# Group-norm statistics scratch moved into spare PSUM columns, with the per-image measuring and statistics steps rescheduled

A Trainium2 kernel in raw Bass, reviewed for correctness before it was run.

## The reference

~~~python
import numpy as np
import jax
import jax.numpy as jnp
def _softmax(x, axis=-1):
    return jax.nn.softmax(x, axis=axis)
def _gelu(x):
    return jax.nn.gelu(x, approximate=True)
def _silu(x):
    return jax.nn.silu(x)
def _sigmoid(x):
    return jax.nn.sigmoid(x)
def _layernorm(x, axis=-1, eps=1e-5):
    m = jnp.mean(x, axis=axis, keepdims=True)
    v = jnp.var(x, axis=axis, keepdims=True)
    return (x - m) / jnp.sqrt(v + eps)
def _scatter_add(tgt, idx, src, axis=0):
    return tgt.at[idx].add(src)
def _segment_sum(src, seg, n):
    return jax.ops.segment_sum(src, seg, n)
kernel_name = 'mk_conv_preact_d1_conv_nchw256_efd0a5'
def setup_inputs(seed: int = 0):
    np.random.seed(seed)
    _w = jnp.asarray
    def _rec_inputs():
        import jax
        import jax.numpy as jnp
        _gk = jax.random.key(seed)
        x = -0.0003957 + 1 * jax.random.normal(jax.random.fold_in(_gk, 1), (16, 256, 56, 56), jnp.float32)
        return x
    x = _rec_inputs()
    def _L0_conv_setup():
        import jax, jax.numpy as jnp
        import numpy as np
        OFFSETS8 = ((0, 1), (0, -1), (1, 0), (-1, 0), (1, 1), (1, -1), (-1, 1), (-1, -1))
        DIRS = 8
        key = jax.random.key(seed)
        k1, k2, k3, k4 = jax.random.split(key, 4)
        B, C, H, W = (16, 256, 56, 56)
        x = jax.random.normal(k1, (B, C, H, W), dtype=jnp.float32)
        dw_weight = jax.random.normal(k2, (C, 1, 3, 3), dtype=jnp.float32) * 0.1
        pw_weight = jax.random.normal(k3, (DIRS * C, C), dtype=jnp.float32) * 0.05
        pw_bias = jax.random.normal(k4, (DIRS * C,), dtype=jnp.float32) * 0.01
        return {'x': x, 'dw_weight': dw_weight, 'pw_weight': pw_weight, 'pw_bias': pw_bias}
    _L0_conv_all = _L0_conv_setup()
    _L0_conv_in = {k: v for k, v in _L0_conv_all.items() if k in ('dw_weight', 'pw_weight', 'pw_bias', )}
    del _L0_conv_all
    return {
        "x": x,
        "L0_conv_dw_weight": _L0_conv_in["dw_weight"],
        "L0_conv_pw_weight": _L0_conv_in["pw_weight"],
        "L0_conv_pw_bias": _L0_conv_in["pw_bias"],
    }
def reference(x, L0_conv_dw_weight, L0_conv_pw_weight, L0_conv_pw_bias):
    import jax
    import jax.numpy as jnp
    def _L0_conv_ref(x, dw_weight, pw_weight, pw_bias):
        import jax, jax.numpy as jnp
        import numpy as np
        OFFSETS8 = ((0, 1), (0, -1), (1, 0), (-1, 0), (1, 1), (1, -1), (-1, 1), (-1, -1))
        DIRS = 8
        B, C, H, W = x.shape
        h = jax.lax.conv_general_dilated(x, dw_weight, window_strides=(1, 1), padding=((1, 1), (1, 1)), dimension_numbers=('NCHW', 'OIHW', 'NCHW'), feature_group_count=C)
        h = jax.nn.gelu(h, approximate=False)
        maps = jnp.einsum('bchw,oc->bohw', h, pw_weight) + pw_bias[None, :, None, None]
        maps = maps.reshape(B, DIRS, C, H, W)
        out = jnp.zeros_like(x)
        for i, (dx, dy) in enumerate(OFFSETS8):
            diff = jnp.roll(x, shift=(dy, dx), axis=(-2, -1)) - x
            out = out + maps[:, i] * diff
        return out
    def _gn(v, G=32, eps=1e-5):
        B_, C_, H_, W_ = v.shape
        g = v.reshape(B_, G, C_ // G, H_, W_)
        m = jnp.mean(g, axis=(2, 3, 4), keepdims=True)
        s = jnp.var(g, axis=(2, 3, 4), keepdims=True)
        return ((g - m) / jnp.sqrt(s + eps)).reshape(v.shape)
    def _ln_c(v, eps=1e-6):
        m = jnp.mean(v, axis=1, keepdims=True)
        s = jnp.var(v, axis=1, keepdims=True)
        return (v - m) / jnp.sqrt(s + eps)
    def _ln_t(v, eps=1e-5):
        m = jnp.mean(v, axis=-1, keepdims=True)
        s = jnp.var(v, axis=-1, keepdims=True)
        return (v - m) / jnp.sqrt(s + eps)
    def _to_tokens(v):
        B_, C_, H_, W_ = v.shape
        return v.reshape(B_, C_, H_ * W_).transpose(0, 2, 1)
    def _from_tokens(t, like):
        B_, C_, H_, W_ = like.shape
        return t.transpose(0, 2, 1).reshape(B_, C_, H_, W_)
    x = x + _L0_conv_ref(_gn(x), L0_conv_dw_weight, L0_conv_pw_weight, L0_conv_pw_bias)
    return x
_drawn_inputs = setup_inputs
def setup_inputs(seed=0):
    import zlib
    import numpy as np
    out = dict(_drawn_inputs(seed))
    spreads = {}
    factors = {}
    for name, (base, spread) in spreads.items():
        noise = np.random.default_rng([zlib.crc32(name.encode()), seed]).standard_normal(out[name].shape)
        drawn = base * np.exp(spread * noise) if base else spread * noise
        out[name] = jnp.asarray(drawn.astype(out[name].dtype))
    for name, factor in factors.items():
        out[name] = (out[name] * factor).astype(out[name].dtype)
    return out
~~~

## The kernel before

This version passed the check below.

~~~python
import concourse.bass as bass
from concourse import mybir
from contextlib import ExitStack
import itertools
def preact_directional_conv(nc, x, pw_t, pw_b, dw, out):
    F32, F32R = mybir.dt.float32, mybir.dt.float32r
    ALU, ACT, AX = mybir.AluOpType, mybir.ActivationFunctionType, mybir.AxisListType
    P = 128
    B, C, H, W = x.shape
    HALVES = C // P
    DIRS = 8
    ROWS = 8
    TILES = H // ROWS
    PX = ROWS * W
    HP, WP = H + 2, W + 2
    TR = ROWS + 2
    PLANE = HP * WP
    GROUP = 8
    EPS = 1e-5
    STEPS = 2 * TILES
    BODIES = B // 2
    BANK = 512
    SLICES = 2
    SROWS = H // SLICES
    UP, DOWN, NEG = 0, 4, slice(1, 4)
    PAIRS = ((1, 5), (2, 6), (3, 7), (0, 4))
    GX_ROW = (1, 0, 2)
    NP = len(PAIRS)
    UNITS = HALVES * NP
    TAPS = 9
    CENTER = TAPS // 2
    TAPS_DVE = tuple(t for t in range(TAPS) if t != CENTER)
    NT = len(TAPS_DVE)
    CSTEPS = TILES
    SINGLE = CSTEPS - 1
    XROWS = 2 * TR
    H_SLOT = (0, 1, 2, 3, 0, 1, 2, 3, 1, 0, 2, 1, 3, 2)
    H_SLOTS = 4
    FIELD_AT = (0, 1, 2, 0, 1, 2, 0, 2, 0, 1, 2, 0, 1, 2)
    FIELD_FRESH = (0, 3, 6, 7, 8, 11)
    GXR, GXW = 3 * ROWS + 2, W + 1
    GYR, GYW = 3 * ROWS + 1, W
    assert len(FIELD_AT) == STEPS == len(H_SLOT)
    UNITS_BODY = STEPS * UNITS
    MAP_GROUPS = 3
    CONV_BANK = 2 * MAP_GROUPS
    GROUPS = [q % MAP_GROUPS for q in range(UNITS_BODY - 4)] + [0, 1, 0, 2]
    assert (UNITS_BODY - 4) % MAP_GROUPS == 0
    def last_user(q):
        p = q - 1
        while GROUPS[p % UNITS_BODY] != GROUPS[q]:
            p -= 1
        return p
    x_src = x.rearrange("b (g p) h w -> b g p h w", p=P)
    out_dst = out.rearrange("b (g p) h w -> b p g (h w)", p=P)
    x_all, out_all = x.rearrange("b c h w -> b c (h w)"), out.rearrange("b c h w -> b c (h w)")
    ctx = ExitStack()
    with ctx:
        def sb(name, shape, dt=F32):
            return ctx.enter_context(nc.sbuf_tensor(name, shape, dt))
        def sem(name):
            return ctx.enter_context(nc.semaphore(name))
        def window(base, dims):
            return bass.AP(base.tensor, base.offset, [list(base.ap[0])] + [list(d) for d in dims])
        xpad_t = [sb(f"xpad{i}", [P, HALVES * PLANE]) for i in range(2)]
        xpad = [t[:].rearrange("p (g r c) -> p g r c", g=HALVES, c=WP) for t in xpad_t]
        xn = [sb(f"xn{i}", [P, XROWS, WP]) for i in range(2)]
        hid = sb("hid", [P, 2, PX])
        hhi = sb("hhi", [P, H_SLOTS, 2, PX], F32R)
        hlo = sb("hlo", [P, H_SLOTS, 2, PX], F32R)
        PAIR_SUMS = HALVES * 2 * 2 * PX
        sums_t = sb("acc", [P, 2 * PAIR_SUMS + PAIR_SUMS // 2])
        acc = [sums_t[:, i * PAIR_SUMS:(i + 1) * PAIR_SUMS].rearrange("p (g s t x) -> p g s t x", g=HALVES, s=2, t=2)
               for i in range(2)]
        acc.append(sums_t[:, 2 * PAIR_SUMS:].rearrange("p (g s t x) -> p g s t x", g=HALVES, s=2, t=1))
        products = sb("products", [P, 5, 2, PX])
        GX_ALL = HALVES * GXR * GXW
        fields = sb("fields", [P, GX_ALL + HALVES * GYR * GYW])
        gx = fields[:, 0:GX_ALL].rearrange("p (g r c) -> p g r c", g=HALVES, c=GXW)
        gy = fields[:, GX_ALL:].rearrange("p (g r c) -> p g r c", g=HALVES, c=GYW)
        first = sums_t[:, 0:HALVES * H * W]
        first = first.rearrange("p (g c r w) -> p g c r w", g=HALVES, c=SLICES, w=W)
        w_raw = xpad_t[1][:, 0:HALVES * DIRS * C].rearrange("p (k m) -> p k m", k=HALVES)
        w_hi = sb("w_hi", [P, HALVES, DIRS * C], F32R)
        w_lo = sb("w_lo", [P, HALVES, DIRS * C], F32R)
        dw_f = sb("dw_f", [P, HALVES, 9])
        pb_f = sb("pb_f", [P, HALVES, DIRS])
        zeros = sb("zeros", [P, 2, WP])
        neg_half = sb("neg_half", [P, HALVES])
        squares_out = sb("squares_out", [P, SROWS, W], mybir.dt.bfloat16)
        part_sums = sb("part_sums", [P, HALVES, SLICES])
        part_neg = sb("part_neg", [P, HALVES, SLICES])
        part_sq = sb("part_sq", [P, HALVES, SLICES])
        part_var = sb("part_var", [P, HALVES, SLICES])
        moments = sb("moments", [P, 32])
        mom_t = sb("mom_t", [P, 32])
        sums = sb("sums", [P, 4])
        mean_t = sb("mean_t", [P, 32])
        dev_t = sb("dev_t", [P, 32])
        devs_t = sb("devs_t", [P, 32])
        mean_b = sb("mean_b", [P, 32])
        devs_b = sb("devs_b", [P, 32])
        var_eps = sb("var_eps", [P, HALVES])
        rstd = [sb(f"rstd{i}", [P, HALVES]) for i in range(2)]
        shift = [sb(f"shift{i}", [P, HALVES]) for i in range(2)]
        bias = [sb(f"bias{i}", [P, HALVES, DIRS]) for i in range(2)]
        psum = ctx.enter_context(nc.psum_tensor("psum", [P, 8, BANK], F32))
        def rows_of(par, g, c):
            return xpad[par][:, g, 1 + c * SROWS:1 + (c + 1) * SROWS, 1:W + 1]
        def conv_of(n, c):
            b = 2 if isinstance(n, int) and c == 1 else CONV_BANK
            return psum[:, b:b + 2, 0:PX]
        def maps(q):
            b = 2 * GROUPS[q % UNITS_BODY]
            return psum[:, b:b + 2, 0:PX]
        def unit_map(u, side):
            k, g = divmod(u, HALVES)
            return PAIRS[k][side], g
        def step_of(c):
            ip, s = (c // CSTEPS) % 2, c % CSTEPS
            return ip, s, s % 2, 2 * (s // 2)
        def place_of(n):
            b, t = divmod(n, TILES)
            if t == TILES - 1:
                return b, 2, b, t, 1
            k = b * TPAIRS + t // 2
            return b, k % 2, k // 2, t - t % 2, 2
        def sums_of(n):
            return acc[place_of(n)[1]][:, :, :, n % TILES - place_of(n)[3], :]
        def h_part(h, t, nl, kk):
            base = nl - t
            if t == TILES - 1:
                return h[:, H_SLOT[base + SINGLE], kk, :]
            return h[:, H_SLOT[base + 2 * (t // 2) + kk], t % 2, :]
        weights_in = sem("weights_in")
        small_in = sem("small_in")
        first_in = [[sem(f"first_in{g}{c}") for c in range(SLICES)] for g in range(HALVES)]
        x_in = [[sem(f"x_in{i}{g}") for g in range(HALVES)] for i in range(2)]
        laid = [sem(f"laid{i}") for i in range(2)]
        left_sent = [sem(f"left_sent{i}") for i in range(2)]
        all_sent = [sem(f"all_sent{i}") for i in range(3)]
        consts = sem("consts")
        pb_sum = sem("pb_sum")
        w_sum = sem("w_sum")
        w_hi_s = sem("w_hi_s")
        w_lo_s = sem("w_lo_s")
        first_s = sem("first_s")
        measure = sem("measure")
        stat = sem("stat")
        scales = sem("scales")
        wraps = sem("wraps")
        field_s = sem("field_s")
        xn_s = sem("xn_s")
        start_s = sem("start_s")
        tap_s = sem("tap_s")
        gelu_s = sem("gelu_s")
        hhi_s = sem("hhi_s")
        hlo_s = sem("hlo_s")
        maps_s = sem("maps_s")
        biased_s = sem("biased_s")
        scaled_s = sem("scaled_s")
        prod_s = sem("prod_s")
        added_s = sem("added_s")
        sends = sem("sends")
        fold_s = sem("fold_s")
        last_x = sem("last_x")
        final_s = sem("final_s")
        last_sent = [sem(f"last_sent{g}") for g in range(HALVES)]
        ADDS = NP - 1
        PROD0, ADD0 = UNITS, ADDS
        TPAIRS = TILES // 2
        HALF_STEPS = 2 * SLICES + 2
        MEASURES = HALVES * HALF_STEPS
        STAT = 10
        SCALES = 3
        CONSTS = 5
        PB_SUMS = 5
        FIRST = SLICES + 2 + 2 * (SLICES - 1)
        XN_OF = tuple(2 * HALVES - 1 if s == SINGLE else 2 if s < 2 else 1 for s in range(CSTEPS))
        START_OF = tuple(HALVES if s == SINGLE else 1 for s in range(CSTEPS))
        TAPS_OF = tuple(HALVES * NT if s == SINGLE else NT for s in range(CSTEPS))
        def upto(table, b0, c):
            return b0 * sum(table) + ((c // CSTEPS) * sum(table) + sum(table[:c % CSTEPS]))
        GELU_AT, START_AT, HHI_AT, NORM_AT = 0, 1, 2, 7
        WRAP_AT = (4, 3)
        MEASURE_AT = ((0, 3), (0, 4), (0, 5), (0, 6), (1, 3), (1, 4), (1, 5), (1, 6), (2, 2), (2, 3), (2, 4), (2, 5))
        STATS_TILE, SCALES_TILE = 2, 3
        assert len(MEASURE_AT) == MEASURES
        block = ctx.enter_context(nc.Block())
        def run(body):
            for i in range(BODIES):
                body(i * STEPS, i * 2, i == BODIES - 1)
        @block.sync
        def _(sp):
            def load_image(b, par):
                for g in range(HALVES):
                    sp.dma_start(xpad[par][:, g, 1:H + 1, 1:W + 1], x_src[b, g]).then_inc(x_in[par][g], 16)
            for g in range(HALVES):
                for c in range(SLICES):
                    sp.dma_start(first[:, g, c], x_src[0, g, :, c * SROWS:(c + 1) * SROWS, :]).then_inc(
                        first_in[g][c], 16)
            sp.dma_start(dw_f[:], dw.rearrange("(g p) t -> p g t", p=P)).then_inc(small_in, 16)
            sp.dma_start(pb_f[:], pw_b).then_inc(small_in, 16)
            sp.dma_start(w_raw, pw_t.rearrange("(k p) m -> p k m", p=P)).then_inc(weights_in, 16)
            sp.wait_ge(w_lo_s, 1)
            load_image(1, 1)
            def body(n0, b0, last):
                for nl in range(STEPS):
                    t, par = nl % TILES, (nl // TILES) % 2
                    if t == 0:
                        sp.wait_ge(field_s, n0 * 2 + (2 * nl + 4))
                        sp.dma_start(out_all[b0 + par], x_all[b0 + par]).then_inc(laid[par], 16)
                    if t == TILES - 2 and not last:
                        sp.wait_ge(field_s, n0 * 2 + (2 * nl + 4))
                        load_image(b0 + par + 2, par)
            run(body)
            sp.wait_ge(laid[1], 16 * BODIES)
            for g in range(HALVES):
                sp.wait_ge(final_s, g + 1)
                sp.dma_start(out_dst[B - 1, :, g, (TILES - 1) * PX:TILES * PX],
                             products[:, g, 0, :]).then_inc(last_sent[g], 16)
            for g in range(HALVES):
                sp.wait_ge(last_sent[g], 16)
            for i in range(2):
                sp.wait_ge(all_sent[i], 16 * (B * TPAIRS // 2))
            sp.wait_ge(all_sent[2], 16 * (B - 1))
        @block.gpsimd
        def _(pool):
            nc.gpsimd.memset(neg_half[:], -0.5).then_inc(consts, 1)
            nc.gpsimd.memset(zeros[:], 0.0).then_inc(consts, 1)
            nc.gpsimd.memset(moments[:], 0.0).then_inc(consts, 1)
            for i in range(2):
                nc.gpsimd.memset(xn[i][:], 0.0).then_inc(consts, 1)
            pool.sem_inc(added_s, ADD0)
            pool.wait_ge(consts, CONSTS)
            for g in range(HALVES):
                for c in range(SLICES):
                    pool.wait_ge(first_in[g][c], 16)
                    nc.gpsimd.tensor_copy(rows_of(0, g, c), first[:, g, c]).then_inc(x_in[0][g], 16 // SLICES)
            def norm_scales(j, par):
                pool.wait_ge(stat, j * STAT + STAT)
                nc.gpsimd.tensor_tensor(rstd[par][:], var_eps[:], neg_half[:], ALU.pow).then_inc(scales, 1)
                pool.wait_ge(scales, j * SCALES + 1)
                nc.gpsimd.tensor_tensor(shift[par][:], mean_b[:, 0:3:2], rstd[par][:], ALU.mult).then_inc(scales, 1)
                nc.gpsimd.tensor_tensor(bias[par][:], pb_f[:], window(rstd[par][:], [[1, HALVES], [0, DIRS]]),
                                        ALU.mult).then_inc(scales, 1)
            def split_h(n, c):
                pool.wait_ge(hhi_s, n + (c + 1))
                slot = H_SLOT[c % STEPS]
                nc.gpsimd.tensor_tensor(hlo[:, slot], hid[:], hhi[:, slot].bitcast(F32),
                                        ALU.subtract).then_inc(hlo_s, 1)
            def differences(b0, nl, axis):
                t, ip = nl % TILES, (nl // TILES) % 2
                if t == 0 and axis == 0:
                    pool.wait_ge(wraps, b0 * 4 + (nl // TILES) * 4 + 4)
                lo = 0 if nl % STEPS in FIELD_FRESH else 1
                v, r, f = xpad[ip], t * ROWS, FIELD_AT[nl % STEPS] * ROWS
                if axis == 0:
                    nc.gpsimd.tensor_tensor(gx[:, :, f + 2 * lo:f + TR, :], v[:, :, r + 2 * lo:r + TR, 1:WP],
                                            v[:, :, r + 2 * lo:r + TR, 0:WP - 1],
                                            ALU.subtract).then_inc(field_s, 1)
                else:
                    nc.gpsimd.tensor_tensor(gy[:, :, f + lo:f + ROWS + 1, :], v[:, :, r + lo + 1:r + TR, 1:W + 1],
                                            v[:, :, r + lo:r + ROWS + 1, 1:W + 1],
                                            ALU.subtract).then_inc(field_s, 1)
            def add_pair(n0, nl, k):
                pool.wait_ge(prod_s, n0 * UNITS + (nl * UNITS + (k + 1) * HALVES + PROD0))
                if k > 1:
                    pool.wait_ge(added_s, n0 * ADDS + (nl * ADDS + k - 1 + ADD0))
                if k == 1:
                    a, p = sums_of(n0 + nl)[:, 1], products[:, 0]
                else:
                    a = sums_of(n0 + nl).rearrange("p g s x -> p (g s) x")
                    p = products[:, 2 * k - 3:2 * k - 1].rearrange("p g s x -> p (g s) x")
                nc.gpsimd.tensor_tensor(a, a, p, ALU.add).then_inc(added_s, 1)
            def send(n, sign, done):
                b, buf, used, t, width = place_of(n)
                pool.sem_inc(sends, 1)
                pool.dma_start(out_dst[b, :, :, t * PX:(t + width) * PX],
                               acc[buf][:, :, sign].rearrange("p g t x -> p g (t x)"),
                               accum_op=ALU.add).then_inc(done[buf], 16)
            def send_left(n):
                if n % TILES == 1:
                    pool.wait_ge(laid[n // TILES % 2], 16 * (n // TILES // 2 + 1))
                pool.wait_ge(added_s, (n + 1) * ADDS + ADD0)
                send(n, 0, left_sent)
            def send_right(n):
                b, buf, used, t, width = place_of(n)
                pool.wait_ge(left_sent[buf], 16 * (used + 1))
                send(n, 1, all_sent)
            def fold(n):
                pool.wait_ge(added_s, (n + 1) * ADDS + ADD0)
                a = sums_of(n)
                nc.gpsimd.tensor_tensor(a[:, :, 1], a[:, :, 1], a[:, :, 0], ALU.add).then_inc(fold_s, 1)
            def send_folded(n):
                pool.wait_ge(fold_s, n // TILES + 1)
                send(n, 1, all_sent)
            pool.wait_ge(pb_sum, PB_SUMS)
            norm_scales(0, 0)
            pool.wait_ge(w_hi_s, 1)
            nc.gpsimd.tensor_tensor(w_lo[:], w_raw, w_hi[:].bitcast(F32), ALU.subtract).then_inc(w_lo_s, 1)
            pool.wait_ge(first_s, FIRST)
            for axis in range(2):
                differences(0, 0, axis)
            split_h(0, 0)
            split_h(0, 1)
            def body(n0, b0, last):
                for nl in range(STEPS):
                    t, par = nl % TILES, nl // TILES
                    more = lambda k: not (last and nl + k >= STEPS)
                    n = n0 + nl
                    if more(1):
                        differences(b0, nl + 1, 0)
                    if t == 0 and n:
                        send_folded(n - 1)
                    elif t and t % 2 == 0:
                        send_left(n - 1)
                    if more(1):
                        differences(b0, nl + 1, 1)
                    if more(2):
                        split_h(n0, nl + 2)
                    if more(1):
                        add_pair(n0, nl, 1)
                    if t == SCALES_TILE and not (last and par):
                        norm_scales(b0 + par + 1, 1 - par)
                    if more(1):
                        add_pair(n0, nl, 2)
                    if t and t % 2 == 0:
                        send_right(n - 1)
                    if more(1):
                        add_pair(n0, nl, 3)
                        if t == TILES - 1:
                            fold(n)
            run(body)
        @block.scalar
        def _(act):
            def wrap(b, par):
                for g in range(HALVES):
                    act.wait_ge(x_in[par][g], (b - par) * 8 + 16)
                v = xpad[par]
                nc.scalar.copy(v[:, :, 1:H + 1, 0:1], v[:, :, 1:H + 1, W:W + 1]).then_inc(wraps, 1)
                nc.scalar.copy(v[:, :, 1:H + 1, W + 1:WP], v[:, :, 1:H + 1, 1:2]).then_inc(wraps, 1)
                act.wait_ge(wraps, b * 4 + 2)
                nc.scalar.copy(v[:, :, 0:1, :], v[:, :, H:H + 1, :]).then_inc(wraps, 1)
                nc.scalar.copy(v[:, :, H + 1:HP, :], v[:, :, 1:2, :]).then_inc(wraps, 1)
            def slice_sum(rows, g, c):
                nc.scalar.activation(squares_out[:], rows, ACT.Copy,
                                     accum_out=part_sums[:, g, c:c + 1]).then_inc(measure, 1)
            def minus_mean(g):
                nc.scalar.activation(part_neg[:, g, :], part_sums[:, g, :], ACT.Copy, scale=-1.0 / (H * W),
                                     accum_out=moments[:, 2 * g:2 * g + 1]).then_inc(measure, 1)
            def slice_squares(rows, g, c):
                nc.scalar.activation(squares_out[:], rows, ACT.Square, bias=moments[:, 2 * g:2 * g + 1],
                                     accum_out=part_sq[:, g, c:c + 1]).then_inc(measure, 1)
            def variance(g):
                nc.scalar.activation(part_var[:, g, :], part_sq[:, g, :], ACT.Copy, scale=1.0 / (H * W),
                                     accum_out=moments[:, 2 * g + 1:2 * g + 2]).then_inc(measure, 1)
            def measure_step(b, par, i):
                g, j = divmod(i, HALF_STEPS)
                if j == 0:
                    act.wait_ge(x_in[par][g], (b - par) * 8 + 16)
                if i:
                    act.wait_ge(measure, b * MEASURES + i)
                else:
                    act.wait_ge(stat, b * STAT)
                if j < SLICES:
                    slice_sum(rows_of(par, g, j), g, j)
                elif j == SLICES:
                    minus_mean(g)
                elif j <= 2 * SLICES:
                    slice_squares(rows_of(par, g, j - SLICES - 1), g, j - SLICES - 1)
                else:
                    variance(g)
            def measure_first():
                act.wait_ge(consts, CONSTS)
                for i in range(HALF_STEPS):
                    if i < SLICES:
                        act.wait_ge(first_in[0][i], 16)
                    if i:
                        act.wait_ge(measure, i)
                    if i < SLICES:
                        slice_sum(first[:, 0, i], 0, i)
                    elif i == SLICES:
                        minus_mean(0)
                    elif i <= 2 * SLICES:
                        slice_squares(first[:, 0, i - SLICES - 1], 0, i - SLICES - 1)
                    else:
                        variance(0)
                act.wait_ge(first_s, SLICES + 2)
                act.wait_ge(measure, HALF_STEPS)
                slice_squares(first[:, 1, SLICES - 1], 1, SLICES - 1)
                act.wait_ge(first_s, FIRST)
                act.wait_ge(measure, HALF_STEPS + 1)
                variance(1)
                act.sem_inc(measure, MEASURES - HALF_STEPS - 2)
            def normalise(b0, c):
                ip, s, g, t = step_of(c)
                to, v = xn[c % 2], xpad[ip]
                if s == 0:
                    act.wait_ge(scales, b0 * SCALES + ((c // CSTEPS) * SCALES + SCALES))
                if s == SINGLE:
                    t = TILES - 1
                    halves = to[:].rearrange("p (g r) c -> p g r c", g=HALVES)
                    nc.scalar.copy(halves[:, :, TR - 1:TR, :], zeros[:, :, None, :]).then_inc(xn_s, 1)
                    for g in range(HALVES):
                        nc.scalar.activation(
                            halves[:, g, 0:TR - 1, 1:W + 1], v[:, g, t * ROWS:t * ROWS + TR - 1, 1:W + 1],
                            ACT.Identity, bias=shift[ip][:, g:g + 1], scale=rstd[ip][:, g:g + 1]).then_inc(xn_s, 1)
                    return
                r0 = 0 if t else 1
                if t == 0:
                    nc.scalar.copy(to[:, 0:1, :], zeros[:, 0:1, :]).then_inc(xn_s, 1)
                nc.scalar.activation(
                    to[:, r0:TR + ROWS, 1:W + 1], v[:, g, t * ROWS + r0:t * ROWS + TR + ROWS, 1:W + 1],
                    ACT.Identity, bias=shift[ip][:, g:g + 1], scale=rstd[ip][:, g:g + 1]).then_inc(xn_s, 1)
            def start_conv(n0, b0, c):
                ip, s, g, t = step_of(c)
                conv = conv_of(n0, c)
                act.wait_ge(xn_s, upto(XN_OF, b0, c + 1))
                if c >= 2:
                    act.wait_ge(gelu_s, n0 + (c if c > 2 else 1))
                if s == SINGLE:
                    for g in range(HALVES):
                        nc.scalar.activation(conv[:, g, :].rearrange("p (r c) -> p r c", c=W),
                                             xn[c % 2][:, g * TR + 1:g * TR + 1 + ROWS, 1:1 + W], ACT.Copy,
                                             scale=dw_f[:, g, CENTER:CENTER + 1]).then_inc(start_s, 1)
                    return
                nc.scalar.activation(conv.rearrange("p a (r c) -> p a r c", c=W),
                                     xn[c % 2][:, 1:1 + 2 * ROWS, 1:1 + W].rearrange("p (a r) c -> p a r c", a=2),
                                     ACT.Copy, scale=dw_f[:, g, CENTER:CENTER + 1]).then_inc(start_s, 1)
            def gelu(n0, b0, c):
                act.wait_ge(tap_s, upto(TAPS_OF, b0, c + 1))
                if c:
                    act.wait_ge(hlo_s, n0 + c)
                nc.scalar.activation(hid[:], conv_of(n0, c), ACT.Gelu).then_inc(gelu_s, 1)
            def split_h_hi(n0, c):
                act.wait_ge(gelu_s, n0 + (c + 1))
                nc.scalar.copy(hhi[:, H_SLOT[c % STEPS]], hid[:]).then_inc(hhi_s, 1)
            def add_bias(n0, nl, u):
                ip, q = (nl // TILES) % 2, nl * UNITS + u
                for side in range(2):
                    d, g = unit_map(u, side)
                    act.wait_ge(maps_s, n0 * (2 * UNITS) + (2 * q + side + 1))
                    m = maps(q)[:, side, :]
                    nc.scalar.activation(m, m, ACT.Identity, bias=bias[ip][:, g, d:d + 1],
                                         scale=rstd[ip][:, g:g + 1]).then_inc(biased_s, 1)
            measure_first()
            wrap(0, 0)
            act.wait_ge(small_in, 32)
            for c in range(2):
                normalise(0, c)
                start_conv(0, 0, c)
            gelu(0, 0, 0)
            normalise(0, 2)
            start_conv(0, 0, 2)
            split_h_hi(0, 0)
            gelu(0, 0, 1)
            split_h_hi(0, 1)
            normalise(0, 3)
            def body(n0, b0, last):
                for nl in range(STEPS):
                    t, par = nl % TILES, nl // TILES
                    more = lambda k: not (last and nl + k >= STEPS)
                    for u in range(UNITS):
                        add_bias(n0, nl, u)
                        if (t, u) in MEASURE_AT and not (last and par):
                            measure_step(b0 + par + 1, 1 - par, MEASURE_AT.index((t, u)))
                        if u == GELU_AT and more(2):
                            gelu(n0, b0, nl + 2)
                        if u == START_AT and more(3):
                            start_conv(n0, b0, nl + 3)
                        if u == HHI_AT and more(2):
                            split_h_hi(n0, nl + 2)
                        if u == NORM_AT and more(4):
                            normalise(b0, nl + 4)
                        if (t, u) == WRAP_AT and not (last and par):
                            wrap(b0 + par + 1, 1 - par)
            run(body)
        @block.vector
        def _(dve):
            def group_stats(b):
                done = [0]
                def then(ins):
                    ins.then_inc(stat, 1)
                    done[0] += 1
                def wait():
                    dve.wait_ge(stat, b * STAT + done[0])
                by8 = lambda v: v.rearrange("p (a e) -> p a e", e=GROUP)
                wide = lambda v: window(v, [[1, 32 // GROUP], [0, GROUP]])
                dve.wait_ge(measure, b * MEASURES + MEASURES)
                then(nc.vector.transpose(mom_t[:], moments[:]))
                yield
                wait()
                then(nc.vector.reduce_sum(sums[:], by8(mom_t[:]), axis=AX.X))
                yield
                wait()
                then(nc.vector.tensor_scalar(by8(mean_t[:]), wide(sums[:]), 1.0 / GROUP, None, ALU.mult))
                yield
                wait()
                then(nc.vector.tensor_tensor(dev_t[:], mom_t[:], mean_t[:], ALU.subtract))
                yield
                wait()
                then(nc.vector.tensor_tensor(dev_t[:], dev_t[:], dev_t[:], ALU.mult))
                yield
                wait()
                then(nc.vector.reduce_sum(sums[:], by8(dev_t[:]), axis=AX.X))
                yield
                wait()
                then(nc.vector.tensor_scalar(by8(devs_t[:]), wide(sums[:]), 1.0 / GROUP, None, ALU.mult))
                yield
                wait()
                then(nc.vector.transpose(mean_b[:], mean_t[:]))
                yield
                then(nc.vector.transpose(devs_b[:], devs_t[:]))
                yield
                wait()
                then(nc.vector.scalar_tensor_tensor(var_eps[:], mean_b[:, 1:4:2], EPS, devs_b[:, 0:3:2],
                                                    ALU.add, ALU.add))
                yield
            def product(n0, nl, u, to):
                t, q = nl % TILES, nl * UNITS + u
                k, g = divmod(u, HALVES)
                r = FIELD_AT[nl] * ROWS
                if u == 0:
                    dve.wait_ge(field_s, n0 * 2 + (2 * nl + 2))
                if k < len(GX_ROW):
                    at = (g * GXR + r + GX_ROW[k]) * GXW
                    field = window(fields[:, at:at + 1], [[1, 2], [GXW, ROWS], [1, W]])
                else:
                    at = GX_ALL + (g * GYR + r) * GYW
                    field = window(fields[:, at:at + 1], [[GYW, 2], [GYW, ROWS], [1, W]])
                dve.wait_ge(biased_s, n0 * (2 * UNITS) + (2 * q + 2))
                return nc.vector.tensor_tensor(to.rearrange("p s (r c) -> p s r c", c=W),
                                               maps(q).rearrange("p s (r c) -> p s r c", c=W), field, ALU.mult)
            def first_product(n0, nl, g):
                b, buf, used, t, width = place_of(n0 + nl)
                if g == 0 and nl % TILES == t and used:
                    dve.wait_ge(all_sent[buf], 16 * used)
                product(n0, nl, g, sums_of(n0 + nl)[:, g]).then_inc(prod_s, 1)
            def second_product(n0, nl):
                product(n0, nl, HALVES, maps(nl * UNITS + HALVES)).then_inc(scaled_s, 1)
            def second_add(n0, nl):
                u = HALVES
                dve.wait_ge(prod_s, n0 * UNITS + (nl * UNITS + 1 + PROD0))
                dve.wait_ge(scaled_s, n0 + (nl + 1))
                a = sums_of(n0 + nl)[:, 0]
                nc.vector.tensor_tensor(a, maps(nl * UNITS + u), a, ALU.add).then_inc(prod_s, 1)
            def kept_product(n0, nl, u):
                k, g = divmod(u, HALVES)
                if g == 0 or k == 1:
                    dve.wait_ge(added_s, n0 * ADDS + (nl * ADDS + k - ADDS + ADD0))
                product(n0, nl, u, products[:, 2 * k - 3 + g if k > 1 else 0]).then_inc(prod_s, 1)
            def last_tile(n0, nl):
                n, par = n0 + nl, (nl // TILES) % 2
                a, r = sums_of(n), 1 + (TILES - 1) * ROWS
                first_product(n0, nl, 0)
                first_product(n0, nl, 1)
                dve.wait_ge(added_s, n * ADDS + ADD0)
                for u in range(HALVES, UNITS):
                    g = u % HALVES
                    product(n0, nl, u, maps(nl * UNITS + u)).then_inc(scaled_s, 1)
                    if u == HALVES:
                        dve.wait_ge(prod_s, n * UNITS + HALVES + PROD0)
                        right = a[:, :, 1].rearrange("p g (r c) -> p g r c", c=W)
                        nc.vector.tensor_tensor(right, right, xpad[par][:, :, r:r + ROWS, 1:W + 1],
                                                ALU.add).then_inc(last_x, 1)
                        dve.wait_ge(last_x, 1)
                    dve.wait_ge(prod_s, n * UNITS + (u - HALVES) + 1 + PROD0)
                    dve.wait_ge(scaled_s, n + (u - HALVES) + 1)
                    nc.vector.tensor_tensor(a[:, g], maps(nl * UNITS + u), a[:, g], ALU.add).then_inc(prod_s, 1)
                    if u >= UNITS - HALVES:
                        dve.wait_ge(prod_s, n * UNITS + u + 1 + PROD0)
                        nc.vector.tensor_tensor(products[:, g, 0, :], a[:, g, 0], a[:, g, 1],
                                                ALU.add).then_inc(final_s, 1)
            def tap(n0, b0, c, j):
                ip, s, g, t = step_of(c)
                conv = conv_of(n0, c)
                ky, kx = divmod(TAPS_DVE[j], 3)
                if s == SINGLE:
                    for g in range(HALVES):
                        if j == 0:
                            dve.wait_ge(start_s, upto(START_OF, b0, c) + (g + 1))
                        else:
                            dve.wait_ge(tap_s, upto(TAPS_OF, b0, c) + (2 * (j - 1) + g + 1))
                        d = conv[:, g, :].rearrange("p (r c) -> p r c", c=W)
                        nc.vector.scalar_tensor_tensor(
                            d, xn[c % 2][:, g * TR + ky:g * TR + ky + ROWS, kx:kx + W],
                            dw_f[:, g, TAPS_DVE[j]:TAPS_DVE[j] + 1], d, ALU.mult, ALU.add).then_inc(tap_s, 1)
                    return
                if j == 0:
                    dve.wait_ge(start_s, upto(START_OF, b0, c + 1))
                else:
                    dve.wait_ge(tap_s, upto(TAPS_OF, b0, c) + j)
                d = conv.rearrange("p a (r c) -> p a r c", c=W)
                nc.vector.scalar_tensor_tensor(
                    d, xn[c % 2][:, ky:ky + 2 * ROWS, kx:kx + W].rearrange("p (a r) c -> p a r c", a=2),
                    dw_f[:, g, TAPS_DVE[j]:TAPS_DVE[j] + 1], d, ALU.mult, ALU.add).then_inc(tap_s, 1)
            def measure_first():
                dve.wait_ge(consts, CONSTS)
                centered = fields[:, 0:SROWS * W]
                for c in range(SLICES):
                    dve.wait_ge(first_in[1][c], 16)
                    nc.vector.reduce_sum(part_sums[:, 1, c:c + 1], first[:, 1, c].rearrange("p r w -> p (r w)"),
                                         axis=AX.X).then_inc(first_s, 1)
                dve.wait_ge(first_s, SLICES)
                nc.vector.reduce_sum(sums[:, 0:1], part_sums[:, 1, :], axis=AX.X).then_inc(first_s, 1)
                dve.wait_ge(first_s, SLICES + 1)
                nc.vector.tensor_scalar(moments[:, 2:3], sums[:, 0:1], -1.0 / (H * W), None,
                                        ALU.mult).then_inc(first_s, 1)
                for c in range(SLICES - 1):
                    dve.wait_ge(first_s, SLICES + 2 + 2 * c)
                    nc.vector.tensor_scalar(centered, first[:, 1, c].rearrange("p r w -> p (r w)"),
                                            moments[:, 2:3], None, ALU.add).then_inc(first_s, 1)
                    dve.wait_ge(first_s, SLICES + 3 + 2 * c)
                    nc.vector.scalar_tensor_tensor(centered, centered, 1.0, centered, ALU.mult, ALU.mult,
                                                   accum_out=part_sq[:, 1, c:c + 1]).then_inc(first_s, 1)
            def join(v, n, done):
                part = lambda d: v[:, :, d * n:(d + 1) * n]
                nc.vector.scalar_tensor_tensor(part(UP), part(UP), -1.0, part(2), ALU.mult,
                                               ALU.subtract).then_inc(done, 1)
                nc.vector.tensor_tensor(part(DOWN), part(DOWN), part(3), ALU.add).then_inc(done, 1)
                dve.wait_ge(done, 1)
                nc.vector.tensor_tensor(part(UP), part(UP), part(6), ALU.subtract).then_inc(done, 1)
                dve.wait_ge(done, 2)
                nc.vector.tensor_tensor(part(DOWN), part(DOWN), part(7), ALU.add).then_inc(done, 1)
                rest = v[:, :, NEG.start * n:NEG.stop * n]
                nc.vector.tensor_scalar(rest, rest, -1.0, None, ALU.mult).then_inc(done, 1)
            measure_first()
            dve.wait_ge(small_in, 32)
            join(pb_f, 1, pb_sum)
            dve.wait_ge(first_s, FIRST)
            for _step in group_stats(0):
                pass
            dve.wait_ge(weights_in, 16)
            join(w_raw, C, w_sum)
            dve.wait_ge(w_sum, PB_SUMS)
            nc.vector.tensor_copy(w_hi[:], w_raw).then_inc(w_hi_s, 1)
            dve.sem_inc(prod_s, PROD0)
            for c in range(3):
                for j in range(NT):
                    tap(0, 0, c, j)
            stats = iter(())
            def stats_next():
                for _step in itertools.islice(stats, 1):
                    pass
            def body(n0, b0, last):
                nonlocal stats
                for nl in range(STEPS):
                    t, par = nl % TILES, nl // TILES
                    taps = iter(range(NT) if not (last and nl + 3 >= STEPS) else ())
                    def tap_next():
                        for j in itertools.islice(taps, 1):
                            tap(n0, b0, nl + 3, j)
                    if last and nl == STEPS - 1:
                        last_tile(n0, nl)
                        return
                    first_product(n0, nl, 0)
                    stats_next()
                    first_product(n0, nl, 1)
                    stats_next()
                    tap_next()
                    second_product(n0, nl)
                    tap_next()
                    second_add(n0, nl)
                    stats_next()
                    kept_product(n0, nl, 3)
                    stats_next()
                    tap_next()
                    stats_next()
                    kept_product(n0, nl, 4)
                    tap_next()
                    kept_product(n0, nl, 5)
                    tap_next()
                    kept_product(n0, nl, 6)
                    if t == STATS_TILE and not (last and par):
                        stats = iter(group_stats(b0 + par + 1))
                    stats_next()
                    tap_next()
                    stats_next()
                    tap_next()
                    stats_next()
                    kept_product(n0, nl, 7)
                    tap_next()
                    stats_next()
                    stats_next()
            run(body)
        @block.tensor
        def _(pe):
            def make_maps(n0, nl, u):
                t, q = nl % TILES, nl * UNITS + u
                need = nl + (1 if t == TILES - 1 else 2)
                wanted = t % 2 == 0
                pe.wait_ge(prod_s, n0 * UNITS + (last_user(q) + 1 + PROD0))
                if u == 0 and wanted:
                    pe.wait_ge(hhi_s, n0 + need)
                for side in range(2):
                    d, g = unit_map(u, side)
                    col = d * C + g * P
                    steps = [(w, hhi, kk) for kk in range(HALVES) for w in (w_hi, w_lo)]
                    steps += [(w_hi, hlo, kk) for kk in range(HALVES)]
                    for s, (w, h, kk) in enumerate(steps):
                        if u == 0 and side == 0 and s == 2 * HALVES and wanted:
                            pe.wait_ge(hlo_s, n0 + need)
                        last = nc.tensor.matmul(maps(q)[:, side, :], w[:, kk, col:col + P], h_part(h, t, nl, kk),
                                                start=s == 0, stop=s == len(steps) - 1)
                    last.then_inc(maps_s, 1)
            pe.wait_ge(w_lo_s, 1)
            def body(n0, b0, last):
                for nl in range(STEPS):
                    for u in range(UNITS):
                        make_maps(n0, nl, u)
            run(body)
def kernel(x, L0_conv_dw_weight, L0_conv_pw_weight, L0_conv_pw_bias):
    import numpy as np
    import concourse.bacc as bacc
    from concourse.bass_utils import run_bass_kernel_spmd
    x = np.ascontiguousarray(x)
    order = [0, 2, 4, 5, 1, 3, 6, 7]
    c = x.shape[1]
    pw = np.asarray(L0_conv_pw_weight).reshape(8, c, c)[order].reshape(8 * c, c)
    pb = np.asarray(L0_conv_pw_bias).reshape(8, -1, 128)[order]
    arrays = {
        "x": x,
        "pw_t": np.ascontiguousarray(pw.T),
        "pw_b": np.ascontiguousarray(pb.transpose(2, 1, 0)),
        "dw": np.ascontiguousarray(L0_conv_dw_weight).reshape(x.shape[1], 9),
    }
    nc = bacc.Bacc("TRN2", target_bir_lowering=False, num_devices=1)
    args = {k: nc.dram_tensor(k, a.shape, mybir.dt.from_np(a.dtype), kind="ExternalInput").ap()
            for k, a in arrays.items()}
    out = nc.dram_tensor("out", x.shape, mybir.dt.float32, kind="ExternalOutput").ap()
    preact_directional_conv(nc, out=out, **args)
    r = run_bass_kernel_spmd(nc, [arrays], core_ids=[0])
    return r.results[0]["out"]
~~~

## The change

The small group-statistics chain on the vector engine should stop reading two SBUF operands at once. Four of its scratch tiles therefore move into the unused last 64 columns of the two convolution PSUM banks, and one SBUF copy, `dev_s`, keeps the squaring legal. For images 1 to 15 the vector stream issues these steps only between the first and last tap of a convolution, when the scalar engine is not using those banks. The scalar engine's measuring of an image now begins one tile earlier, at the last tile of the image two before it, and the GELU moves one unit later.

~~~diff
--- before.py
+++ after.py
@@ -94,18 +94,17 @@
         part_var = sb("part_var", [P, HALVES, SLICES])
         moments = sb("moments", [P, 32])
         mom_t = sb("mom_t", [P, 32])
         sums = sb("sums", [P, 4])
-        mean_t = sb("mean_t", [P, 32])
-        dev_t = sb("dev_t", [P, 32])
-        devs_t = sb("devs_t", [P, 32])
+        dev_s = sb("dev_s", [P, 32])
         mean_b = sb("mean_b", [P, 32])
-        devs_b = sb("devs_b", [P, 32])
         var_eps = sb("var_eps", [P, HALVES])
         rstd = [sb(f"rstd{i}", [P, HALVES]) for i in range(2)]
         shift = [sb(f"shift{i}", [P, HALVES]) for i in range(2)]
         bias = [sb(f"bias{i}", [P, HALVES, DIRS]) for i in range(2)]
         psum = ctx.enter_context(nc.psum_tensor("psum", [P, 8, BANK], F32))
+        mean_t, dev_t, devs_t, devs_b = (psum[:, CONV_BANK + i // 2, PX + 32 * (i % 2):PX + 32 * (i % 2 + 1)]
+                                         for i in range(4))
         def rows_of(par, g, c):
             return xpad[par][:, g, 1 + c * SROWS:1 + (c + 1) * SROWS, 1:W + 1]
         def conv_of(n, c):
             b = 2 if isinstance(n, int) and c == 1 else CONV_BANK
@@ -170,9 +169,9 @@
         PROD0, ADD0 = UNITS, ADDS
         TPAIRS = TILES // 2
         HALF_STEPS = 2 * SLICES + 2
         MEASURES = HALVES * HALF_STEPS
-        STAT = 10
+        STAT = 11
         SCALES = 3
         CONSTS = 5
         PB_SUMS = 5
         FIRST = SLICES + 2 + 2 * (SLICES - 1)
@@ -180,11 +179,12 @@
         START_OF = tuple(HALVES if s == SINGLE else 1 for s in range(CSTEPS))
         TAPS_OF = tuple(HALVES * NT if s == SINGLE else NT for s in range(CSTEPS))
         def upto(table, b0, c):
             return b0 * sum(table) + ((c // CSTEPS) * sum(table) + sum(table[:c % CSTEPS]))
-        GELU_AT, START_AT, HHI_AT, NORM_AT = 0, 1, 2, 7
+        GELU_AT, START_AT, HHI_AT, NORM_AT = 1, 1, 2, 7
         WRAP_AT = (4, 3)
-        MEASURE_AT = ((0, 3), (0, 4), (0, 5), (0, 6), (1, 3), (1, 4), (1, 5), (1, 6), (2, 2), (2, 3), (2, 4), (2, 5))
+        MEASURE_AT = ((-1, 4), (-1, 6), (-1, 6), (0, 3), (0, 5), (0, 5), (1, 3), (1, 5), (1, 5), (2, 3), (2, 5), (2, 5))
+        MEASURE_SECOND = ((0, 3), (0, 4), (0, 5), (0, 6), (1, 3), (1, 4), (1, 5), (1, 6), (2, 2), (2, 3), (2, 4), (2, 5))
         STATS_TILE, SCALES_TILE = 2, 3
         assert len(MEASURE_AT) == MEASURES
         block = ctx.enter_context(nc.Block())
         def run(body):
@@ -443,8 +443,17 @@
                     act.wait_ge(maps_s, n0 * (2 * UNITS) + (2 * q + side + 1))
                     m = maps(q)[:, side, :]
                     nc.scalar.activation(m, m, ACT.Identity, bias=bias[ip][:, g, d:d + 1],
                                          scale=rstd[ip][:, g:g + 1]).then_inc(biased_s, 1)
+            def measure_at(n, u):
+                b, t = divmod(n, TILES)
+                if t == TILES - 1:
+                    b, t = b + 1, -1
+                if b + 1 < B:
+                    places = MEASURE_AT if b else MEASURE_SECOND
+                    for i in range(MEASURES):
+                        if places[i] == (t, u):
+                            measure_step(b + 1, (b + 1) % 2, i)
             measure_first()
             wrap(0, 0)
             act.wait_ge(small_in, 32)
             for c in range(2):
@@ -462,10 +471,9 @@
                     t, par = nl % TILES, nl // TILES
                     more = lambda k: not (last and nl + k >= STEPS)
                     for u in range(UNITS):
                         add_bias(n0, nl, u)
-                        if (t, u) in MEASURE_AT and not (last and par):
-                            measure_step(b0 + par + 1, 1 - par, MEASURE_AT.index((t, u)))
+                        measure_at(n0 + nl, u)
                         if u == GELU_AT and more(2):
                             gelu(n0, b0, nl + 2)
                         if u == START_AT and more(3):
                             start_conv(n0, b0, nl + 3)
@@ -493,26 +501,26 @@
                 wait()
                 then(nc.vector.reduce_sum(sums[:], by8(mom_t[:]), axis=AX.X))
                 yield
                 wait()
-                then(nc.vector.tensor_scalar(by8(mean_t[:]), wide(sums[:]), 1.0 / GROUP, None, ALU.mult))
+                then(nc.vector.tensor_scalar(by8(mean_t), wide(sums[:]), 1.0 / GROUP, None, ALU.mult))
                 yield
                 wait()
-                then(nc.vector.tensor_tensor(dev_t[:], mom_t[:], mean_t[:], ALU.subtract))
+                then(nc.vector.tensor_tensor(dev_t, mom_t[:], mean_t, ALU.subtract))
+                then(nc.vector.tensor_tensor(dev_s[:], mom_t[:], mean_t, ALU.subtract))
                 yield
                 wait()
-                then(nc.vector.tensor_tensor(dev_t[:], dev_t[:], dev_t[:], ALU.mult))
+                then(nc.vector.tensor_tensor(dev_t, dev_t, dev_s[:], ALU.mult))
                 yield
                 wait()
-                then(nc.vector.reduce_sum(sums[:], by8(dev_t[:]), axis=AX.X))
+                then(nc.vector.reduce_sum(sums[:], by8(dev_t), axis=AX.X))
                 yield
                 wait()
-                then(nc.vector.tensor_scalar(by8(devs_t[:]), wide(sums[:]), 1.0 / GROUP, None, ALU.mult))
+                then(nc.vector.tensor_scalar(by8(devs_t), wide(sums[:]), 1.0 / GROUP, None, ALU.mult))
                 yield
                 wait()
-                then(nc.vector.transpose(mean_b[:], mean_t[:]))
-                yield
-                then(nc.vector.transpose(devs_b[:], devs_t[:]))
+                then(nc.vector.transpose(mean_b[:], mean_t))
+                then(nc.vector.transpose(devs_b, devs_t))
                 yield
                 wait()
                 then(nc.vector.scalar_tensor_tensor(var_eps[:], mean_b[:, 1:4:2], EPS, devs_b[:, 0:3:2],
                                                     ALU.add, ALU.add))
@@ -654,14 +662,15 @@
                     if last and nl == STEPS - 1:
                         last_tile(n0, nl)
                         return
                     first_product(n0, nl, 0)
-                    stats_next()
                     first_product(n0, nl, 1)
-                    stats_next()
                     tap_next()
+                    stats_next()
                     second_product(n0, nl)
+                    stats_next()
                     tap_next()
+                    stats_next()
                     second_add(n0, nl)
                     stats_next()
                     kept_product(n0, nl, 3)
                     stats_next()
@@ -680,10 +689,8 @@
                     tap_next()
                     stats_next()
                     kept_product(n0, nl, 7)
                     tap_next()
-                    stats_next()
-                    stats_next()
             run(body)
         @block.tensor
         def _(pe):
             def make_maps(n0, nl, u):
~~~

## The check

The check is the build for the chip, then a run in the instruction-level simulator with its race detector on. The run must end, and the outputs must be finite and agree with the reference within bounds. The ways it can end:

A. it passes
B. a data race: two accesses to the same memory (SBUF, PSUM or DRAM) that nothing orders, a PSUM bank conflict among them
C. a semaphore race: a wait that different increments can meet, or an increment or clear that is not ordered with a wait and can change what the wait sees
D. deadlock or hang: instructions wait on each other for ever, whether the build finds the cycle, the simulator stops, or the run times out
E. NaN or inf turns up in an output or on the way
F. wrong values: finite, but they differ from the reference by more than the check allows
G. a read of memory that was never written or still holds another tile's data, or an access out of bounds
H. the build refuses the kernel: no space, an operand or instruction that the hardware rules do not allow, or a check of the builder such as low-precision accumulation
I. the chip stops the program with an error

## The review, before the run

**PSUM banks 6 and 7 (most risk).** `mean_t`, `dev_t`, `devs_t` and `devs_b` take columns 448..511 of banks 6 and 7. Conv uses `0:PX` = 0..447 of the same banks, so no bytes overlap. The Trainium skill's PSUM page says two engines in one bank and quadrant collide even on disjoint columns, so every statistics step must avoid ACT's `gelu` and `start_conv`.
- `group_stats` now has 9 yields. After unit 6 of tile 2, three `stats_next()` calls remain: transpose, `reduce_sum`, `mean_t`. All come before tap 7.
- Tile 3 has six calls before `kept_product(n0, nl, 4)`: the `dev_t`/`dev_s` pair, multiply, reduce, `devs_t`, the two transposes, `var_eps`. All follow tap 0 and precede tap 3.
- Tap 0 waits `start_s`. At tile 3 the conv is the SINGLE one, and its first `tap_next()` waits for both starts.
- `gelu` waits `tap_s` for every tap, and the next `start_conv` follows `gelu` on ACT.
- Each PSUM step thus lies between `start_conv(c)` and `gelu(c)`. The two calls after tap 7 were removed.
- Image 0's chain ends before ACT touches bank 6: `normalise` waits `scales`, and Pool waits `stat` for that.
- PE and `add_bias` stay in banks 0..5.

**Least trusted place.** The `mean_t` write in tile 2 is followed by unit 7 and tap 7. Of the vector engine's semaphores, ACT's `gelu` in tile 3 waits only on `tap_s`, so the order rests on the vector FIFO finishing in order. Every tap and statistics instruction is on that one FIFO. PE already uses the same rule, with one increment on the last of six matmuls.

**`stat` counts.** Increments per image: 1 transpose, 2 sum, 3 mean, 4 and 5 dev pair, 6 multiply, 7 sum, 8 devs, 9 and 10 transposes, 11 `var_eps`. `STAT = 11` matches. `wait()` uses the running count, so the multiply waits 5, `devs_b` waits 8 and `var_eps` waits 10. Reuse of `sums`, `dev_s` and `devs_b` by the next image is covered by those waits.

**Earlier measuring.** At tile 6 of image b, ACT measures image b+2 in the same `xpad` parity.
- SP issued that load at tile 5, after `field_s` covers tile 6's differences.
- `normalise` of tile 6 finished long before: it runs at tile 2, and `start_conv` waits `xn_s`.
- The first step waits `x_in` ≥ (image − par)·8 + 16, exactly that load.
- It also waits `stat` ≥ image·11, met by tile 3, so overwriting `moments` is safe.
- No wait cycle: the load needs nothing from ACT after tile 6 unit 4.

**Step coverage.** Image 1 takes all 12 steps from `MEASURE_SECOND`. Images 2..15 take 3 at tile −1 and 9 at tiles 0..2. Repeated places run in index order, each waiting on `measure`. `b + 1 < B` stops at image 15, whose load is in the seventh body. All steps end by (2, 5), before the bias of unit 6, so DVE's `measure` wait cannot block.

**Pool's reads of `mean_b` and `var_eps`.** ACT waits `scales` at tile 3 before finishing the next image's measuring, and DVE waits on that measuring before overwriting either tile.

**GELU at unit 1.** `start_conv` was already at unit 1 and follows `gelu`. `split_h_hi` stays at unit 2, so no new dependency cycle.

**Operand rules.** Each changed vector instruction has at most one PSUM tensor input; `dev_t * dev_s` replaces the square. All PSUM writes are fp32. GpSimd reads only `mean_b` and `var_eps`, both in SBUF. A vector transpose with PSUM source and destination is new here; nothing in the code contradicts it.

**Uninitialised reads, numerics, space.** Every scratch tile is fully written before it is read. The arithmetic is unchanged, and SBUF use falls.

A 80%, B 8%, C 1%, D 2%, E 1%, F 2%, G 1%, H 4%, I 1%
Forecast: A

## The result

The version passed the check. It also gave the right result on a Trainium2 chip.

## An earlier try

An earlier version of this change deadlocked:

~~~text
DeadlockException: Deadlock detected!
simulate(): machine quiescent with 48 timeline(s) still parked — deadlock:
  core 0 I-12346: parked on DeviceAcquire { device: Engine { engine: PE, component: WAIT_STAGE }, role: OTHER, parts: DeviceParts { mask: 65535, mode: 0 } }
  core 0 I-12346: parked on SemWait { wait: SyncWait { sync_type: semaphore, id: 137, ant_name: Some("prod_s"), wait_mode: sem_ge_imm, wait_value: Some(13), wait_reg: None }, receive_overhead_ns: 29 }
  core 0 I-12347: parked on DeviceAcquire { device: Engine { engine: PE, component: WAIT_STAGE }, role: OTHER, parts: DeviceParts { mask: 65535, mode: 0 } }
  core 0 I-12348: parked on DeviceAcquire { device: Engine { engine: PE, component: WAIT_STAGE }, role: OTHER, parts: DeviceParts { mask: 65535, mode: 0 } }
  core 0 I-12349: parked on DeviceAcquire { device: Engine { engine: PE, component: WAIT_STAGE }, role: OTHER, parts: DeviceParts { mask: 65535, mode: 0 } }
  core 0 I-12350: parked on DeviceAcquire { device: Engine { engine: PE, component: WAIT_STAGE }, role: OTHER, parts: DeviceParts { mask: 65535, mode: 0 } }
[cut]
~~~

From that version to this one:

~~~diff
--- before.py
+++ after.py
@@ -183,7 +183,7 @@
         GELU_AT, START_AT, HHI_AT, NORM_AT = 1, 1, 2, 7
         WRAP_AT = (4, 3)
         MEASURE_AT = ((-1, 4), (-1, 6), (-1, 6), (0, 3), (0, 5), (0, 5), (1, 3), (1, 5), (1, 5), (2, 3), (2, 5), (2, 5))
-        MEASURE_SECOND = tuple((max(t, 0), u) for t, u in MEASURE_AT)
+        MEASURE_SECOND = ((0, 3), (0, 4), (0, 5), (0, 6), (1, 3), (1, 4), (1, 5), (1, 6), (2, 2), (2, 3), (2, 4), (2, 5))
         STATS_TILE, SCALES_TILE = 2, 3
         assert len(MEASURE_AT) == MEASURES
         block = ctx.enter_context(nc.Block())
@@ -519,7 +519,6 @@
                 yield
                 wait()
                 then(nc.vector.transpose(mean_b[:], mean_t))
-                yield
                 then(nc.vector.transpose(devs_b, devs_t))
                 yield
                 wait()
@@ -664,12 +663,13 @@
                         last_tile(n0, nl)
                         return
                     first_product(n0, nl, 0)
-                    stats_next()
                     first_product(n0, nl, 1)
-                    stats_next()
                     tap_next()
+                    stats_next()
                     second_product(n0, nl)
+                    stats_next()
                     tap_next()
+                    stats_next()
                     second_add(n0, nl)
                     stats_next()
                     kept_product(n0, nl, 3)
@@ -690,8 +690,6 @@
                     stats_next()
                     kept_product(n0, nl, 7)
                     tap_next()
-                    stats_next()
-                    stats_next()
             run(body)
         @block.tensor
         def _(pe):
~~~

## Why

**Bank sharing.** `mean_t`, `dev_t`, `devs_t` and `devs_b` sit in columns 448..511 of banks 6 and 7, and the convolution uses `0:PX`, 0..447, of the same banks. No bytes overlap. But two engines in one bank and quadrant can still conflict, so DVE's statistics steps must avoid ACT's `gelu` and `start_conv`.

- The generator has nine steps. Three run in tile 2 after `kept_product(n0, nl, 6)`: the `moments` transpose, the sum, the `mean_t` write. Only the third touches PSUM, and tap 7 follows it.
- The other six run in tile 3, all after tap 0 and before tap 3. Tap 0 waits `start_s`, and on this SINGLE convolution it waits for both halves.
- `gelu` waits `tap_s` for every tap: `act.wait_ge(tap_s, upto(TAPS_OF, b0, c + 1))`. The next `start_conv` follows `gelu` on ACT.
- So for images 1 to 15 every PSUM step lies between one `start_conv` and the `gelu` of that convolution. Image 0's chain runs before the first `start_conv`: `normalise` waits `scales`, and Pool waits `stat` for that. `mean_t` has no wait of its own before `gelu`; DVE finishing in order covers it, with unit 7's product and tap 7 behind it.

In the earlier try the chain had ten steps, two `stats_next()` calls followed tap 7 and two preceded tap 0. Its five calls in tile 2 would have put the `dev_t` pair and the multiply after tap 7, where nothing holds `gelu` off bank 6. That placement was not run: that run stopped in tile 0, and `stats` is filled only in tile 2.

**Order of the measuring steps.** The earlier try decides this one. Its `tuple((max(t, 0), u) for t, u in MEASURE_AT)` put image 1's steps 0, 1, 2 at (0,4), (0,6), (0,6), but left step 3 at (0,3).

- On ACT, step 3 comes first in code order. It waits for `measure` ≥ 12 + 3 = 15.
- Image 0 leaves `measure` at 6 + 2 + 4 = 12. The three missing increments belong to steps 0 to 2, later in ACT's own stream. ACT waits on itself.
- ACT has biased units 0 to 3, so `biased_s` is 8. DVE's unit 4 needs 10, and `prod_s` stays at 8 + 4 = 12.
- PE's unit 7 uses the same group as unit 4, so it waits for `prod_s` ≥ 4 + 1 + 8 = 13. That is the printed `wait_value: Some(13)`.

The present `MEASURE_SECOND` keeps index order: (0,3) to (0,6), (1,3) to (1,6), (2,2) to (2,5). `MEASURE_AT` is in order too, because tile −1 precedes tile 0.

**Counts.** The `dev_s` write adds an increment, so each image gives 11, and `STAT = 11`. Had it stayed at 10, Pool's `pool.wait_ge(stat, j * STAT + STAT)` would pass for image 0 after the second transpose, before `var_eps` is written. Not run.

**Earlier measuring.** At tile 6 of image b, ACT waits `x_in` for the load of image b+2. SP issues that load at tile 5, once the `field_s` count covers tile 6's differences. `stat` for image b+1 is complete by tile 3, so `moments` is free.

**Operands.** `nc.vector.tensor_tensor(dev_t, dev_t, dev_s[:], ALU.mult)` has one PSUM input. Squaring `dev_t` directly would have two, and the Trainium skill's "PSUM — Partial Sum Buffer" page says the second reads as zeros. Not run here.

**Not settled.** The tool text is cut before any ACT line, so the stuck ACT wait is inferred from the code and PE's value 13. No run isolates the moved `stats_next()` calls or the GELU at unit 1.

## On a chip

The chip run shown gave the right result, so nothing that failed there remains from that one run. The same PSUM page says a bank collision depends on accesses meeting in time, and that a read near the edge of the overlap can return wrong data without the error; what keeps the kernel clear of that is the order in the code, for images 1 to 15 `start_s` before the steps and `tap_s` after them, and for image 0 `stat` and `scales` before the first `start_conv`.

## The review in hindsight

The forecast was right. The step that decided it was "Each PSUM step thus lies between `start_conv(c)` and `gelu(c)`", reached by counting nine steps against the `stats_next()` calls of tiles 2 and 3 and placing each between taps. The second was the step coverage, with "Repeated places run in index order, each waiting on `measure`". That sentence covers steps that share a place; what hung the earlier try was the order across places, where step 3 stood before steps 0 to 2 on ACT.

Two points were thin. For the `mean_t` write, the review supported in-order finishing on DVE with "PE already uses the same rule", which is another engine. The nearer support, which the review also named, is in the code: unit 7's product and tap 7 itself stand between that write and the `tap_s` count that `gelu` waits for. Index order across different places was not stated, and the places of `MEASURE_SECOND` were not listed; the order holds, but it carried the risk that a run showed to be real.

## What to carry to other kernels

When numbered steps are spread over trip positions by a table, and each step waits for the one before it, check that the positions never fall as the step number rises in every table, including one derived from another. A step placed ahead of its predecessor on the same engine waits on its own later instructions. When scratch moves into the spare columns of a PSUM bank that other engines use, disjoint columns are not enough: check, for every scratch access, which wait keeps the other engines out of that bank before it and which after it.
